# Gated causal cross-attention followed by a gated token-routed expert feed-forward layer

A Trainium2 kernel in raw Bass, and a series of changes to it. Each change is traced through the code, then its result is given.

Sixteen batches of 128 rows pass through layer normalization, causal cross-attention with 16 heads in four chunks, and a `tanh`-gated residual, all kept in `xs`. The engines run separate programs: PE does projections, scores, transposes and expert matmuls, ACT does exponentials and many PSUM copies, Vector does maxima, reciprocals, normalization and routing masks, and Pool does splits and scaling. A second phase normalizes the rows again, picks one token per group of 32 for each of 128 slots with `ctrl_sb`, and gathers the picked rows into `routed`. A third phase runs 32 experts from a ring of four `wx` buffers and scatters their results back into `xs` through `permT`. Semaphore counts order everything across engines, PSUM banks are reused by phase, and Vector orders its own `rstd` chain with `dve_step`.

## The inputs

The reference program's inputs, by name, type and shape:

~~~text
x: float32 [16, 128, 256]
ctx_1024: float32 [16, 128, 256]
g_xattn: float32 [1]
g_ffn: float32 [1]
L0_xattn_Wq: float32 [256, 256]
L0_xattn_Wk: float32 [256, 256]
L0_xattn_Wv: float32 [256, 256]
L0_xattn_Wo: float32 [256, 256]
L0_xattn_bo: float32 [256]
L0_ffn_controller: float32 [256, 32, 4]
L0_ffn_f1: float32 [256, 32, 4, 32]
L0_ffn_bias: float32 [32, 4, 32]
L0_ffn_f2: float32 [32, 4, 32, 256]
~~~

## The kernel

This version passes the check below.

~~~python
from contextlib import ExitStack
import concourse.bass as bass
from concourse import mybir
F32 = mybir.dt.float32
F32R = mybir.dt.float32r
I32 = mybir.dt.int32
BF16 = mybir.dt.bfloat16
ALU = mybir.AluOpType
ACT = mybir.ActivationFunctionType
AX_X = mybir.AxisListType.X
P = 128
NB = 16
E = 256
KH = E // P
H = 16
D = E // H
HC = 4
NC = H // HC
DP = 32
VP = 3 * D
NE, NS, F = 32, 4, 32
SLOTS = NE * NS
T = 32
NG = P // T
GROUPS = NB * NG
RING = 4
XC = 4
RSTD_STAGES = 13
EPS = 1e-5
RSQRT_SEED = float(0x5F3759DF)
NEG = -(2.0 ** 100)
def build(nc, x, ctxT, wattn, gbo, ctrl, wexp, constf, out):
    with ExitStack() as ctx:
        def sb(name, shape, dt=F32):
            return ctx.enter_context(nc.sbuf_tensor(name, shape, dt))
        def sem(name):
            return ctx.enter_context(nc.semaphore(name))
        bank = [ctx.enter_context(nc.psum_tensor(f"bank{i}", [P, 512], F32)) for i in range(8)]
        cf = sb("cf", [P, P + HC + P + NG + DP])
        ident = cf[:, 0:P]
        headmask = cf[:, P:P + HC]
        tie = cf[:, P + HC:P + HC + P]
        groupmask = cf[:, P + HC + P:P + HC + P + NG]
        mask = cf[:, P + HC + P + NG:P + HC + P + NG + DP]
        cb = sb("cb", [P, P + HC * DP], BF16)
        identb = cb[:, 0:P]
        causal = cb[:, P:P + HC * DP]
        w = sb("w", [P, 4, KH, E])
        wh = sb("wh", [P, 2, KH, E], F32R)
        wl = sb("wl", [P, 2, KH, E], F32R)
        wk, wq, WV, WO = w[:, 0], w[:, 1], 0, 1
        gb = sb("gb", [P, 2 + E])
        gates_sb, bo_sb = gb[:, 0:2], gb[:, 2:]
        tg = sb("tg", [P, 2])
        ctrl_sb = sb("ctrl_sb", [P, KH, SLOTS])
        xs = sb("xs", [P, NB, E])
        stats = sb("stats", [P, NB, 6])
        mv = sb("mv", [P, NB, 2])
        ve = sb("ve", [P, NB])
        rs = sb("rs", [P, NB])
        nt = sb("nt", [P, NB])
        warm = sb("warm", [P, 1])
        xn = sb("xn", [P, 4, E])
        xT = sb("xT", [P, KH, P])
        cTh = sb("cTh", [P, 2, KH, P], F32R)
        cTl = sb("cTl", [P, 2, KH, P], F32R)
        cT = sb("cT", [P, 2, KH, P])
        kd = sb("kd", [P, 2, KH, HC, P])
        qz = sb("qz", [P, 2, KH, 2, P])
        va = sb("va", [P, 2, H, VP])
        nmax = sb("nmax", [P, H])
        pr = sb("pr", [P, 2, HC, P])
        pT = sb("pT", [P, 2, HC * P])
        psum = sb("psum", [P, H])
        rsum = sb("rsum", [P, H])
        onTh = sb("onTh", [P, KH, P], F32R)
        onTl = sb("onTl", [P, KH, P], F32R)
        rT = sb("rT", [P, KH, P])
        rh = sb("rh", [P, 4, E], F32R)
        rl = sb("rl", [P, 4, E], F32R)
        lt = sb("lt", [P, P])
        gmax = sb("gmax", [P, NG])
        pc = sb("pc", [P, 2, P])
        permT = sb("permT", [P, NB, P])
        permb = sb("permb", [P, NG, P], F32R)
        routed = sb("routed", [P, KH, GROUPS, SLOTS])
        wx = sb("wx", [P, RING, KH * P + E + 1])
        xe = sb("xe", [P, 2, KH, NS, GROUPS])
        hb = sb("hb", [P, 2, NS, GROUPS])
        yg = sb("yg", [P, 2, KH, NG, SLOTS])
        pg = sb("pg", [P, 2, P])
        ys = sb("ys", [P, 2, NG, E])
        x_loaded = [sem(f"x_loaded{i}") for i in range(NB // XC)]
        consts_loaded = sem("consts_loaded")
        maskb_ready = sem("maskb_ready")
        small_loaded = sem("small_loaded")
        gates_loaded = sem("gates_loaded")
        w_loaded = [sem(f"w_loaded{i}") for i in range(4)]
        ctx_loaded = [sem(f"ctx_loaded{i}") for i in range(2)]
        wx_loaded = [sem(f"wx_loaded{i}") for i in range(RING)]
        stored = sem("stored")
        zeroed = sem("zeroed")
        above_ready = sem("above_ready")
        w_high = sem("w_high")
        w_ready = sem("w_ready")
        dve_step = sem("dve_step")
        act_warm = sem("act_warm")
        stats_ready = sem("stats_ready")
        tanh_ready = sem("tanh_ready")
        bo_ready = sem("bo_ready")
        xn_ready = sem("xn_ready")
        xT_done = sem("xT_done")
        xT_ready = sem("xT_ready")
        c_high = sem("c_high")
        c_ready = sem("c_ready")
        k_done = sem("k_done")
        k_ready = sem("k_ready")
        q_done = sem("q_done")
        q_ready = sem("q_ready")
        v_done = sem("v_done")
        v_ready = sem("v_ready")
        onTh_ready = sem("onTh_ready")
        onTl_ready = sem("onTl_ready")
        y_done = sem("y_done")
        xb_ready = sem("xb_ready")
        x1_ready = sem("x1_ready")
        s_done = sem("s_done")
        max_ready = sem("max_ready")
        p_ready = sem("p_ready")
        rsum_ready = sem("rsum_ready")
        pn_ready = sem("pn_ready")
        pT_done = sem("pT_done")
        pT_ready_act = sem("pT_ready_act")
        pT_ready_dve = sem("pT_ready_dve")
        av_done = sem("av_done")
        rn_ready = sem("rn_ready")
        rh_ready = sem("rh_ready")
        rl_ready = sem("rl_ready")
        rT_done = sem("rT_done")
        rT_ready = sem("rT_ready")
        lg_done = sem("lg_done")
        lt_ready = sem("lt_ready")
        gmax_ready = sem("gmax_ready")
        perm_ready = sem("perm_ready")
        pm_done = sem("pm_done")
        pm_ready = sem("pm_ready")
        d_done = sem("d_done")
        d_kept = sem("d_kept")
        xe_ready = sem("xe_ready")
        h_done = sem("h_done")
        h_ready = sem("h_ready")
        e_done = sem("e_done")
        e_kept = sem("e_kept")
        permT_kept = sem("permT_kept")
        yg_ready = sem("yg_ready")
        pg_ready = sem("pg_ready")
        yT_done = sem("yT_done")
        ys_ready = sem("ys_ready")
        c_done = sem("c_done")
        yo_ready = sem("yo_ready")
        BS, BT, BO, BK, BQ, BY = bank[0:2], bank[2], bank[3:5], bank[5], bank[6], bank[7]
        XQ = BQ[:, E:2 * E]
        block = ctx.enter_context(nc.Block())
        @block.sync
        def _(sp):
            sp.dma_start(cT[:, 0], ctxT[0]).then_inc(ctx_loaded[0], 16)
            for i in range(NB // XC):
                lo, hi = i * XC, (i + 1) * XC
                sp.dma_start(xs[:, lo:hi, :], x[lo:hi].rearrange("b s e -> s b e")).then_inc(x_loaded[i], 16)
                if i == 0:
                    sp.dma_start(cT[:, 1], ctxT[1]).then_inc(ctx_loaded[1], 16)
            sp.dma_start(ctrl_sb[:, :, :], ctrl).then_inc(small_loaded, 16)
            for r in range(RING):
                sp.dma_start(wx[:, r], wexp[r]).then_inc(wx_loaded[r], 16)
            with sp.Fori(1, NB // 2) as i:
                b = i * 2
                for k in range(2):
                    sp.wait_ge(c_ready, b + (k - 1))
                    sp.wait_ge(k_done, b + (k - 1))
                    sp.dma_start(cT[:, k], ctxT[b + k]).then_inc(ctx_loaded[k], 16)
            with sp.Fori(1, NE // RING) as i:
                e = i * RING
                for r in range(RING):
                    sp.wait_ge(e_done, e + (r - RING + 1))
                    sp.dma_start(wx[:, r], wexp[e + r]).then_inc(wx_loaded[r], 16)
            with sp.Fori(0, NB // 2) as i:
                b = i * 2
                for k in range(2):
                    sp.wait_ge(yo_ready, b + (k + 1))
                    sp.dma_start(out[b + k], xs[:, b + k, :]).then_inc(stored, 16)
            sp.wait_ge(stored, 16 * NB)
        @block.gpsimd
        def _(pool):
            pool.memset(qz[:, :, :, :, :], 0.0).then_inc(zeroed, 1)
            pool.memset(va[:, :, :, :], 0.0).then_inc(zeroed, 1)
            pool.memset(hb[:, :, :, :], 0.0).then_inc(zeroed, 1)
            pool.wait_ge(consts_loaded, 16)
            pool.tensor_copy(identb, ident).then_inc(maskb_ready, 1)
            for j in range(HC):
                pool.tensor_copy(causal[:, j * DP:(j + 1) * DP], mask).then_inc(maskb_ready, 1)
            def split_context(k, n):
                pool.wait_ge(c_high, n)
                pool.tensor_tensor(cTl[:, k], cT[:, k], cTh[:, k].bitcast(F32), ALU.subtract).then_inc(c_ready, 1)
            def bias_x(b):
                pool.wait_ge(xn_ready, b + 1)
                pool.tensor_tensor(xs[:, b, :], xs[:, b, :], bo_sb[:, :], ALU.add).then_inc(xb_ready, 1)
            def attend(b, k, first=False, final=False):
                for c in range(NC):
                    pool.wait_ge(p_ready, b * NC + (c + 1))
                    pool.wait_ge(rsum_ready, b * NC + (c + 1))
                    pool.tensor_tensor(pr[:, c % 2], pr[:, c % 2],
                                       rsum[:, c * HC:(c + 1) * HC, None].to_broadcast([P, HC, P]), ALU.mult)\
                        .then_inc(pn_ready, 1)
                    if c == 0 and not first and not final:
                        split_context(1 - k, b + 2)
                    if c == 1 and not final:
                        bias_x(b + 1)
            for k in range(2):
                split_context(k, k + 1)
            pool.wait_ge(bo_ready, 1)
            bias_x(0)
            attend(0, 0, first=True)
            with pool.Fori(0, NB // 2 - 1) as i:
                b = i * 2 + 1
                attend(b, 1)
                attend(b + 1, 0)
            attend(NB - 1, 1, final=True)
            def split_rows(b, k4):
                pool.wait_ge(rh_ready, b + 1)
                pool.tensor_tensor(rl[:, k4], xn[:, k4], rh[:, k4].bitcast(F32), ALU.subtract).then_inc(rl_ready, 1)
            def keep_perm(b, k):
                pool.wait_ge(perm_ready, b + 1)
                pool.tensor_copy(permT[:, b, :], pc[:, k, :]).then_inc(permT_kept, 1)
            for b in range(2):
                split_rows(b, b)
            with pool.Fori(0, NB // 4 - 1) as i:
                b = i * 4
                for k4 in range(4):
                    split_rows(b + (k4 + 2), (k4 + 2) % 4)
                    keep_perm(b + k4, k4 % 2)
            for k4 in range(4):
                if k4 < 2:
                    split_rows(NB - 2 + k4, k4 + 2)
                keep_perm(NB - 4 + k4, k4 % 2)
            pool.wait_ge(permT_kept, NB)
            for k in range(2):
                pool.tensor_copy(pg[:, k, :], permT[:, k, :]).then_inc(pg_ready, 1)
            with pool.Fori(1, NB // 2) as i:
                b = i * 2
                for k in range(2):
                    pool.wait_ge(c_done, b + (k - 1))
                    pool.tensor_copy(pg[:, k, :], permT[:, b + k, :]).then_inc(pg_ready, 1)
        @block.tensor
        def _(pe):
            def transpose_x(b, k):
                for h in range(KH):
                    last = pe.transpose(XQ[:, h * P:(h + 1) * P], xn[:, k, h * P:(h + 1) * P], ident)
                last.then_inc(xT_done, 1)
            def project(dst, weight, src, done):
                for o in range(KH):
                    for i in range(KH):
                        last = pe.matmul(dst[:, o * P:(o + 1) * P], weight[:, i, o * P:(o + 1) * P],
                                         src[:, i, :], start=(i == 0), stop=(i == KH - 1))
                last.then_inc(done, 1)
            def project_rows(dst, high, low, m, done):
                parts = [(src[:, i, :], wt[:, m, i, :])
                         for i in range(KH) for src, wt in ((high, wh), (low, wh), (high, wl))]
                for q, (stationary, moving) in enumerate(parts):
                    last = pe.matmul(dst[:, 0:E], stationary, moving, start=(q == 0), stop=(q == len(parts) - 1))
                last.then_inc(done, 1)
            def scores(k, c):
                bs = BS[c % 2][:, :].rearrange("p (h t) -> p h t", h=HC)
                for j in range(P // DP):
                    r = slice(j * DP, (j + 1) * DP)
                    pe.matmul(bs[r, :, r], identb[:, r], causal, start=True, stop=False,
                              tile_position=(0, j * DP), skip_group_check=True)
                for j in range(P // DP):
                    r = slice(j * DP, (j + 1) * DP)
                    last = pe.matmul(bs[r, :, 0:(j + 1) * DP], qz[:, k, c // 2, c % 2, r],
                                     kd[:, k, c // 2, :, 0:(j + 1) * DP], start=False, stop=True,
                                     tile_position=(0, j * DP), skip_group_check=True)
                last.then_inc(s_done, 1)
            def transpose_p(c):
                for j in range(HC):
                    last = pe.transpose(BT[:, j * P:(j + 1) * P], pr[:, c % 2, j, :], ident)
                last.then_inc(pT_done, 1)
            def weigh_v(k, c):
                odd = c % 2
                o = (c // 2) * P
                for j in range(HC):
                    last = pe.matmul(BO[k][j * DP:(j + 1) * DP, o:o + P], va[:, k, c * HC + j, D * (1 - odd):][:, 0:DP],
                                     pT[:, c % 2, j * P:(j + 1) * P], start=(odd == 0), stop=(odd == 1),
                                     tile_position=(0, j * DP), skip_group_check=True)
                last.then_inc(av_done, 1)
            def attend(b, k, first=False, second=False, third=False, final=False):
                for c in range(NC):
                    n = b * NC + c
                    if c == 0:
                        pe.wait_ge(q_ready, b + 1)
                        pe.wait_ge(k_ready, b + 1)
                    if not first or c >= 2:
                        pe.wait_ge(p_ready, n - 1)
                    scores(k, c)
                    if not first or c == 3:
                        if c == 0 or c == 3:
                            pe.wait_ge(pT_ready_dve, 2 * b + (0 if c == 0 else 1))
                        else:
                            pe.wait_ge(pT_ready_act, 2 * b + (c - 2))
                        if c == 3:
                            pe.wait_ge(v_ready, b + 1)
                            if not first and not second:
                                pe.wait_ge(onTl_ready, b - 1)
                        weigh_v(k if c == 3 else 1 - k, (c - 3) % NC)
                    if not first or c >= 2:
                        pe.wait_ge(pn_ready, n - 1)
                        transpose_p((c - 2) % NC)
                    if c == 0 and not final:
                        pe.wait_ge(c_high, b + 2)
                        pe.wait_ge(v_ready, b + 1)
                        project(BK, wk, cT[:, 1 - k], k_done)
                    if c == 1 and not first and not second:
                        pe.wait_ge(onTl_ready, b - 1)
                        if not third:
                            pe.wait_ge(x1_ready, b - 2)
                        project_rows(BY, onTh, onTl, WO, y_done)
                    if c == 1 and not final:
                        pe.wait_ge(xn_ready, b + 2)
                        transpose_x(b, 0)
                    if c == 2 and not final:
                        pe.wait_ge(xT_ready, b + 2)
                        project(BQ, wq, xT, q_done)
                    if c == 3:
                        if not final:
                            pe.wait_ge(k_ready, b + 2)
                            pe.wait_ge(c_ready, b + 2)
                            project_rows(BK, cTh[:, 1 - k], cTl[:, 1 - k], WV, v_done)
            pe.wait_ge(w_loaded[0], 16)
            pe.wait_ge(c_high, 1)
            project(BK, wk, cT[:, 0], k_done)
            pe.wait_ge(consts_loaded, 16)
            pe.wait_ge(xn_ready, 1)
            transpose_x(0, 0)
            pe.wait_ge(w_loaded[1], 16)
            pe.wait_ge(xT_ready, 1)
            project(BQ, wq, xT, q_done)
            pe.wait_ge(w_ready, 1)
            pe.wait_ge(c_ready, 1)
            pe.wait_ge(k_ready, 1)
            project_rows(BK, cTh[:, 0], cTl[:, 0], WV, v_done)
            pe.wait_ge(maskb_ready, 1 + HC)
            pe.wait_ge(above_ready, 2)
            attend(0, 0, first=True)
            pe.wait_ge(w_ready, 2)
            attend(1, 1, second=True)
            attend(2, 0, third=True)
            with pe.Fori(1, (NB - 1) // 2) as i:
                b = i * 2 + 1
                attend(b, 1)
                attend(b + 1, 0)
            attend(NB - 1, 1, final=True)
            pe.wait_ge(pT_ready_dve, 2 * NB)
            weigh_v(1, 1)
            pe.wait_ge(pn_ready, NB * NC - 1)
            transpose_p(2)
            pe.wait_ge(onTl_ready, NB - 1)
            pe.wait_ge(x1_ready, NB - 2)
            project_rows(BY, onTh, onTl, WO, y_done)
            pe.wait_ge(pT_ready_act, 2 * NB - 1)
            weigh_v(1, 2)
            pe.wait_ge(pn_ready, NB * NC)
            transpose_p(3)
            pe.wait_ge(pT_ready_act, 2 * NB)
            weigh_v(1, 3)
            pe.wait_ge(onTl_ready, NB)
            pe.wait_ge(x1_ready, NB - 1)
            project_rows(BY, onTh, onTl, WO, y_done)
            BR, BL, BP = bank[0], bank[1], bank[2]
            BD = ((bank[3], bank[4]), (bank[5], bank[6]))
            def transpose_r(k4):
                for h in range(KH):
                    last = pe.transpose(BR[:, h * P:(h + 1) * P], xn[:, k4, h * P:(h + 1) * P], ident)
                last.then_inc(rT_done, 1)
            def logits():
                for h in range(KH):
                    last = pe.matmul(BL[:, 0:P], ctrl_sb[:, h, :], rT[:, h, :], start=(h == 0), stop=(h == KH - 1))
                last.then_inc(lg_done, 1)
            def route(b, k4, first=False, early=False, left=NB):
                k = k4 % 2
                pe.wait_ge(perm_ready, b + 1)
                if not first:
                    pe.wait_ge(pm_ready, b)
                pe.transpose(BP[:, 0:P], pc[:, k, :], ident).then_inc(pm_done, 1)
                if left > 1:
                    pe.wait_ge(rT_ready, b + 2)
                    pe.wait_ge(lt_ready, b + 1)
                    logits()
                if left > 2:
                    pe.wait_ge(rn_ready, b + 3)
                    transpose_r((k4 + 2) % 4)
                pe.wait_ge(pm_ready, b + 1)
                pe.wait_ge(rl_ready, b + 1)
                if not early:
                    pe.wait_ge(d_kept, b - 1)
                for h in range(KH):
                    for q, part in enumerate((rh, rl)):
                        last = pe.matmul(BD[k][h][:, :], part[:, k4, h * P:(h + 1) * P],
                                         permb[:, :, :].rearrange("p g s -> p (g s)"), start=(q == 0), stop=(q == 1))
                last.then_inc(d_done, 1)
            pe.wait_ge(small_loaded, 16)
            pe.wait_ge(rn_ready, 1)
            transpose_r(0)
            pe.wait_ge(rT_ready, 1)
            logits()
            pe.wait_ge(rn_ready, 2)
            transpose_r(1)
            for b in range(4):
                route(b, b, first=(b == 0), early=(b < 2))
            with pe.Fori(1, (NB - 4) // 4) as i:
                b = i * 4
                for k4 in range(4):
                    route(b + k4, k4)
            for k4 in range(4):
                route(NB - 4 + k4, k4, left=4 - k4)
            BH, BE = bank[0:2], bank[2:4]
            def expert_in(k4):
                k = k4 % 2
                for s in range(NS):
                    for h in range(KH):
                        last = pe.matmul(BH[k][s * F:(s + 1) * F, 0:GROUPS],
                                         wx[:, k4, h * P + s * F:h * P + (s + 1) * F], xe[:, k, h, s, :],
                                         start=(h == 0), stop=(h == KH - 1), tile_position=(0, s * F))
                last.then_inc(h_done, 1)
            def expert_out(k4):
                k = k4 % 2
                for h in range(KH):
                    last = pe.matmul(BE[k][:, h * E:(h + 1) * E], wx[:, k4, KH * P + h * P:KH * P + (h + 1) * P],
                                     hb[:, k].rearrange("p s g -> p (s g)"), start=True, stop=True)
                last.then_inc(e_done, 1)
            def expert(e, k4, loads, first=False, final=False):
                if not final:
                    pe.wait_ge(wx_loaded[(k4 + 1) % 4], loads)
                    pe.wait_ge(xe_ready, e + 2)
                    if not first:
                        pe.wait_ge(h_ready, e)
                    expert_in((k4 + 1) % 4)
                pe.wait_ge(h_ready, e + 1)
                if not isinstance(e, int) or e >= 2:
                    pe.wait_ge(e_kept, e - 1)
                expert_out(k4)
            pe.wait_ge(d_kept, NB)
            pe.wait_ge(wx_loaded[0], 16)
            pe.wait_ge(xe_ready, 1)
            expert_in(0)
            for e in range(4):
                expert(e, e, 16 if e < 3 else 32, first=(e == 0))
            with pe.Fori(1, (NE - 4) // 4) as i:
                e = i * 4
                for k4 in range(4):
                    expert(e + k4, k4, e * 4 + (16 if k4 < 3 else 32))
            for k4 in range(4):
                expert(NE - 4 + k4, k4, 16 * (NE // 4), final=(k4 == 3))
            BY2, BC = (bank[4:6], bank[6:8]), bank[0:2]
            def transpose_y(k):
                for g in range(NG):
                    for h in range(KH):
                        o = (g % 2) * E + h * P
                        last = pe.transpose(BY2[k][g // 2][:, o:o + P], yg[:, k, h, g, :], ident)
                last.then_inc(yT_done, 1)
            def combine(b, k, early=False, final=False):
                if not final:
                    pe.wait_ge(yg_ready, b + 2)
                    if not isinstance(b, int) or b >= 1:
                        pe.wait_ge(ys_ready, b)
                    transpose_y(1 - k)
                pe.wait_ge(ys_ready, b + 1)
                pe.wait_ge(pg_ready, b + 1)
                if not early:
                    pe.wait_ge(yo_ready, b - 1)
                for g in range(NG):
                    last = pe.matmul(BC[k][g * T:(g + 1) * T, 0:E], pg[:, k, g * T:(g + 1) * T],
                                     ys[:, k, g, :], start=True, stop=True, tile_position=(0, g * T))
                last.then_inc(c_done, 1)
            pe.wait_ge(e_kept, NE)
            pe.wait_ge(yg_ready, 1)
            transpose_y(0)
            combine(0, 0, early=True)
            combine(1, 1, early=True)
            with pe.Fori(1, (NB - 2) // 2) as i:
                b = i * 2
                for k in range(2):
                    combine(b + k, k)
            combine(NB - 2, 0)
            combine(NB - 1, 1, final=True)
        @block.scalar
        def _(act):
            act.dma_start(w[:, 0], wattn[:, 0]).then_inc(w_loaded[0], 16)
            act.dma_start(cf[:, :], constf).then_inc(consts_loaded, 16)
            act.dma_start(w[:, 1], wattn[:, 1]).then_inc(w_loaded[1], 16)
            act.wait_ge(act_warm, 1)
            act.activation(warm[:, :], warm[:, :], ACT.Exp)
            act.dma_start(gb[:, :], gbo).then_inc(gates_loaded, 16)
            for i in range(2, 4):
                act.dma_start(w[:, i], wattn[:, i]).then_inc(w_loaded[i], 16)
            def keep_q(k):
                for r in range(2):
                    last = act.activation(qz[64 * r:64 * r + 64, k, :, r, :],
                                          BQ[64 * r:64 * r + 64, 0:E].rearrange("p (h t) -> p h t", h=KH),
                                          ACT.Copy, scale=float(D) ** -0.5)
                last.then_inc(q_ready, 1)
            def keep_v(k):
                act.activation(va[:, k, :, D:2 * D], BK[:, 0:E].rearrange("p (h d) -> p h d", h=H), ACT.Copy)\
                    .then_inc(v_ready, 1)
            def keep_pT(c):
                act.activation(pT[:, c % 2, :], BT[:, :], ACT.Copy).then_inc(pT_ready_act, 1)
            def keep_onT(k):
                act.activation(onTh[:, :, :], BO[k][:, 0:E].rearrange("p (h t) -> p h t", h=KH), ACT.Copy)\
                    .then_inc(onTh_ready, 1)
            def context_high(k):
                act.activation(cTh[:, k], cT[:, k], ACT.Copy).then_inc(c_high, 1)
            def softmax(b, k, loads=None, first=False, second=False, final=False):
                for c in range(NC):
                    n = b * NC + c
                    if not first or c >= 2:
                        act.wait_ge(pT_done, n - 1)
                    if c < 2 and not first:
                        keep_pT(c)
                    act.wait_ge(max_ready, n + 1)
                    for j in range(HC):
                        last = act.activation(pr[:, c % 2, j, :], BS[c % 2][:, j * P:(j + 1) * P], ACT.Exp,
                                              bias=nmax[:, c * HC + j:c * HC + j + 1],
                                              accum_out=psum[:, c * HC + j:c * HC + j + 1])
                    last.then_inc(p_ready, 1)
                    if c == 0 and loads is not None:
                        act.wait_ge(ctx_loaded[k], loads)
                        context_high(k)
                    if c == 2 and not final:
                        act.wait_ge(q_done, b + 2)
                        keep_q(1 - k)
                    if c == 3:
                        if not final:
                            act.wait_ge(v_done, b + 2)
                            keep_v(1 - k)
                        if not first:
                            act.wait_ge(av_done, b * NC)
                            if not second:
                                act.wait_ge(y_done, b - 1)
                            keep_onT(1 - k)
            for k in range(2):
                act.wait_ge(ctx_loaded[k], 16)
                context_high(k)
            act.wait_ge(gates_loaded, 16)
            act.activation(tg[:, :], gates_sb[:, :], ACT.Tanh).then_inc(tanh_ready, 1)
            act.wait_ge(q_done, 1)
            act.wait_ge(zeroed, 2)
            keep_q(0)
            act.wait_ge(v_done, 1)
            keep_v(0)
            softmax(0, 0, 32, first=True)
            softmax(1, 1, 32, second=True)
            softmax(2, 0, 48)
            with act.Fori(1, NB // 2 - 2) as i:
                b = i * 2 + 1
                for k in range(2):
                    softmax(b + k, 1 - k, i * 16 + (32 + 16 * k))
            softmax(NB - 3, 1, 16 * (NB // 2))
            softmax(NB - 2, 0)
            softmax(NB - 1, 1, final=True)
            act.wait_ge(pT_done, NB * NC - 1)
            keep_pT(0)
            act.wait_ge(pT_done, NB * NC)
            keep_pT(1)
            act.wait_ge(av_done, NB * NC)
            act.wait_ge(y_done, NB - 1)
            keep_onT(1)
            def keep_r():
                act.activation(rT[:, :, :], bank[0][:, 0:E].rearrange("p (h t) -> p h t", h=KH), ACT.Copy)\
                    .then_inc(rT_ready, 1)
            def keep_d(b, k):
                act.wait_ge(d_done, b + 1)
                for h in range(KH):
                    last = act.activation(routed[:, h, bass.ds(b * NG, NG), :],
                                          bank[3 + 2 * k + h][:, :].rearrange("p (g s) -> p g s", g=NG), ACT.Copy)
                last.then_inc(d_kept, 1)
            def rows_high(b, k4):
                act.wait_ge(rn_ready, b + 1)
                act.activation(rh[:, k4], xn[:, k4], ACT.Copy).then_inc(rh_ready, 1)
            def route(b, k4, left=NB):
                if left > 2:
                    rows_high(b + 2, (k4 + 2) % 4)
                    act.wait_ge(rT_done, b + 3)
                    keep_r()
                keep_d(b, k4 % 2)
            for b in range(2):
                rows_high(b, b)
                act.wait_ge(rT_done, b + 1)
                keep_r()
            with act.Fori(0, NB // 4 - 1) as i:
                b = i * 4
                for k4 in range(4):
                    route(b + k4, k4)
            for k4 in range(4):
                route(NB - 4 + k4, k4, left=4 - k4)
            with act.Fori(0, NE // 2) as i:
                e = i * 2
                for k in range(2):
                    act.wait_ge(e_done, e + (k + 1))
                    act.activation(routed[:, :, :, bass.ds((e + k) * NS, NS)],
                                   bank[2 + k][:, :].rearrange("p (h s g) -> p h g s", h=KH, s=NS), ACT.Copy)\
                        .then_inc(e_kept, 1)
            with act.Fori(0, NB // 2) as i:
                b = i * 2
                for k in range(2):
                    act.wait_ge(yT_done, b + (k + 1))
                    for q in range(2):
                        last = act.activation(ys[:, k, 2 * q:2 * q + 2, :],
                                              bank[4 + 2 * k + q][:, :].rearrange("p (g e) -> p g e", g=2), ACT.Copy)
                    last.then_inc(ys_ready, 1)
        @block.vector
        def _(dve):
            steps = [0]
            def step(ins):
                steps[0] += 1
                ins.then_inc(dve_step, 1)
            def rstd(stage, lo, hi):
                m, q, v, y, t = mv[:, lo:hi, 0], mv[:, lo:hi, 1], ve[:, lo:hi], rs[:, lo:hi], nt[:, lo:hi]
                if stage > 0:
                    dve.wait_ge(dve_step, steps[0])
                if stage == 0:
                    dve.tensor_tensor(m, stats[:, lo:hi, 1], stats[:, lo:hi, 4], ALU.add)
                    dve.tensor_tensor(q, stats[:, lo:hi, 1], stats[:, lo:hi, 4], ALU.subtract)
                    step(dve.tensor_tensor(v, stats[:, lo:hi, 2], stats[:, lo:hi, 5], ALU.add))
                elif stage == 1:
                    dve.tensor_scalar(m, m, 0.5, None, ALU.mult)
                    dve.tensor_scalar(v, v, 1.0 / E, EPS, ALU.mult, ALU.add)
                    step(dve.tensor_tensor(q, q, q, ALU.mult))
                elif stage == 2:
                    step(dve.scalar_tensor_tensor(v, q, 0.25, v, ALU.mult, ALU.add))
                elif stage == 3:
                    dve.tensor_scalar(y.bitcast(I32), v.bitcast(I32), -0.5, RSQRT_SEED, ALU.mult, ALU.add)
                    step(dve.tensor_scalar(q, v, -0.5, None, ALU.mult))
                elif stage % 3 == 1:
                    step(dve.tensor_tensor(t, q, y, ALU.mult))
                elif stage % 3 == 2:
                    step(dve.tensor_tensor(t, t, y, ALU.mult))
                else:
                    step(dve.scalar_tensor_tensor(y, t, 1.5, y, ALU.add, ALU.mult))
            def rstd_ready():
                dve.wait_ge(dve_step, steps[0])
            def statistics(lo, hi):
                for b in range(lo, hi):
                    if b == lo or b % XC == 0:
                        dve.wait_ge(x_loaded[b // XC], 16)
                    last = dve.bn_stats(stats[:, b, :], xs[:, b, :])
                step(last)
            dve.memset(warm[:, :], 0.0).then_inc(act_warm, 1)
            for c in range(2):
                dve.memset(BS[c][:, :], NEG).then_inc(above_ready, 1)
            statistics(0, XC)
            rstd_ready()
            for stage in range(RSTD_STAGES):
                rstd(stage, 0, XC)
            rstd_ready()
            def split_weight(m):
                dve.wait_ge(w_loaded[2 + m], 16)
                dve.tensor_copy(wh[:, m], w[:, 2 + m]).then_inc(w_high, 1)
                dve.wait_ge(w_high, m + 1)
                dve.tensor_tensor(wl[:, m], w[:, 2 + m], wh[:, m].bitcast(F32), ALU.subtract).then_inc(w_ready, 1)
            def normalize(b, k, ready):
                dve.tensor_scalar(xn[:, k, :], xs[:, b, :], mv[:, b, 0:1], rs[:, bass.ds(b, 1)],
                                  ALU.subtract, ALU.mult).then_inc(ready, 1)
            def keep_k(k, h):
                return dve.tensor_tensor(kd[:, k, h], BK[:, None, h * P:(h + 1) * P].to_broadcast([P, HC, P]),
                                         headmask[:, :, None].to_broadcast([P, HC, P]), ALU.mult)
            def keep_x(b):
                dve.wait_ge(xT_done, b + 1)
                dve.tensor_copy(xT[:, :, :], XQ.rearrange("p (h t) -> p h t", h=KH)).then_inc(xT_ready, 1)
            def inverse_sums(n, c):
                dve.wait_ge(p_ready, n + 1)
                dve.reciprocal(rsum[:, c * HC:(c + 1) * HC], psum[:, c * HC:(c + 1) * HC]).then_inc(rsum_ready, 1)
            def low_part(b, k):
                dve.wait_ge(onTh_ready, b + 1)
                dve.tensor_tensor(onTl[:, :, :], BO[k][:, 0:E].rearrange("p (h t) -> p h t", h=KH),
                                  onTh[:, :, :].bitcast(F32), ALU.subtract).then_inc(onTl_ready, 1)
            def residual(b):
                dve.scalar_tensor_tensor(xs[:, b, :], BY[:, 0:E], tg[:, 0:1], xs[:, b, :], ALU.mult, ALU.add)\
                    .then_inc(x1_ready, 1)
            def keep_pT(c):
                dve.tensor_copy(pT[:, c % 2, :], BT[:, :]).then_inc(pT_ready_dve, 1)
            def attend(b, k, first=False, second=False, last_but_one=False, final=False, rows=None):
                late = not first and not second
                for c in range(NC):
                    n = b * NC + c
                    dve.wait_ge(s_done, n + 1)
                    dve.tensor_reduce(nmax[:, c * HC:(c + 1) * HC], BS[c % 2][:, :].rearrange("p (j t) -> p j t", j=HC),
                                      AX_X, ALU.max, negate=True).then_inc(max_ready, 1)
                    if rows is not None:
                        rstd(3 * c, *rows)
                    if not first or c >= 1:
                        inverse_sums(n - 1, (c - 1) % NC)
                    if rows is not None:
                        rstd(3 * c + 1, *rows)
                    if c == 0 and late:
                        low_part(b - 2, k)
                    if c >= 2:
                        dve.wait_ge(pT_done, n - 1)
                        keep_pT(c)
                    if c == 0 and not final:
                        dve.wait_ge(k_done, b + 2)
                        keep_k(1 - k, 0)
                    if c == 1 and not final:
                        keep_k(1 - k, 1).then_inc(k_ready, 1)
                        keep_x(b + 1)
                    if rows is not None:
                        rstd(3 * c + 2, *rows)
                    if first:
                        statistics(XC + 3 * c, XC + 3 * (c + 1))
                    if c == 2 and late:
                        dve.wait_ge(y_done, b - 1)
                        dve.wait_ge(xb_ready, b - 1)
                        residual(b - 2)
                        dve.wait_ge(x1_ready, b - 1)
                        dve.bn_stats(stats[:, b - 2, :], xs[:, b - 2, :]).then_inc(stats_ready, 1)
                    if c == 3 and rows is not None:
                        rstd(RSTD_STAGES - 1, *rows)
                    if c == 3 and not final and not last_but_one:
                        normalize(b + 2, 0, xn_ready)
            normalize(0, 0, xn_ready)
            dve.wait_ge(consts_loaded, 16)
            dve.wait_ge(k_done, 1)
            keep_k(0, 0)
            keep_k(0, 1).then_inc(k_ready, 1)
            keep_x(0)
            split_weight(0)
            normalize(1, 0, xn_ready)
            dve.wait_ge(gates_loaded, 16)
            dve.wait_ge(tanh_ready, 1)
            dve.tensor_scalar(bo_sb[:, :], bo_sb[:, :], tg[:, 0:1], None, ALU.mult).then_inc(bo_ready, 1)
            split_weight(1)
            attend(0, 0, first=True)
            rstd_ready()
            attend(1, 1, second=True, rows=(XC, NB))
            rstd_ready()
            attend(2, 0)
            attend(3, 1)
            with dve.Fori(2, (NB - 2) // 2) as i:
                b = i * 2
                for k in range(2):
                    attend(b + k, k)
            attend(NB - 2, 0, last_but_one=True)
            dve.wait_ge(stats_ready, NB - 3)
            attend(NB - 1, 1, final=True, rows=(0, NB - 3))
            inverse_sums(NB * NC - 1, NC - 1)
            low_part(NB - 2, 0)
            def finish_attention(b):
                dve.wait_ge(y_done, b + 1)
                dve.wait_ge(xb_ready, b + 1)
                residual(b)
                dve.wait_ge(x1_ready, b + 1)
                dve.bn_stats(stats[:, b, :], xs[:, b, :]).then_inc(stats_ready, 1)
            finish_attention(NB - 2)
            rstd_ready()
            normalize(0, 0, rn_ready)
            low_part(NB - 1, 1)
            for b in range(1, 3):
                normalize(b, b, rn_ready)
            finish_attention(NB - 1)
            lg = lt[:, :].rearrange("p (g t) -> p g t", g=NG)
            def add_ramp(b):
                dve.wait_ge(lg_done, b + 1)
                dve.tensor_tensor(lt[:, :], bank[1][:, 0:P], tie, ALU.add).then_inc(lt_ready, 1)
            def pick(b, k, early):
                dve.wait_ge(lt_ready, b + 1)
                dve.tensor_reduce(gmax[:, :], lg, AX_X, ALU.max).then_inc(gmax_ready, 1)
                dve.wait_ge(gmax_ready, b + 1)
                if not early:
                    dve.wait_ge(permT_kept, b - 1)
                dve.tensor_tensor(pc[:, k, :].rearrange("p (g t) -> p g t", g=NG), lg,
                                  gmax[:, :, None].to_broadcast([P, NG, T]), ALU.is_equal).then_inc(perm_ready, 1)
            def spread(b):
                dve.wait_ge(pm_done, b + 1)
                dve.tensor_tensor(permb[:, :, :], bank[2][:, None, 0:P].to_broadcast([P, NG, P]),
                                  groupmask[:, :, None].to_broadcast([P, NG, P]), ALU.mult).then_inc(pm_ready, 1)
            def route(b, k4, early=False, left=NB, stages=()):
                spread(b)
                for stage in stages[:2]:
                    rstd(stage, NB - 3, NB)
                if left > 1:
                    add_ramp(b + 1)
                if left > 3:
                    normalize(b + 3, (k4 + 3) % 4, rn_ready)
                for stage in stages[2:]:
                    rstd(stage, NB - 3, NB)
                if left > 1:
                    pick(b + 1, (k4 + 1) % 2, early)
            add_ramp(0)
            pick(0, 0, True)
            dve.wait_ge(stats_ready, NB)
            for b in range(4):
                route(b, b, early=(b == 0), stages=range(4 * b, min(4 * b + 4, RSTD_STAGES)))
            rstd_ready()
            with dve.Fori(1, (NB - 4) // 4) as i:
                b = i * 4
                for k4 in range(4):
                    route(b + k4, k4)
            for k4 in range(4):
                route(NB - 4 + k4, k4, left=4 - k4)
            def stage(e, k):
                dve.tensor_copy(xe[:, k].rearrange("p h s g -> p h g s"),
                                routed[:, :, :, bass.ds(e * NS, NS)]).then_inc(xe_ready, 1)
            def hidden(e, k4, loads=None, early=False, left=NE):
                k = k4 % 2
                if not early:
                    dve.wait_ge(e_done, e - 1)
                dve.wait_ge(wx_loaded[k4], loads)
                dve.wait_ge(h_done, e + 1)
                for s in range(NS):
                    r = slice(s * F, (s + 1) * F)
                    last = dve.tensor_scalar(hb[r, k, s, :], bank[k][r, 0:GROUPS], wx[r, k4, KH * P + E:],
                                             0.0, ALU.add, ALU.max)
                last.then_inc(h_ready, 1)
                if left > 2:
                    stage(e + 2, k)
            dve.wait_ge(d_kept, NB)
            stage(0, 0)
            stage(1, 1)
            dve.wait_ge(zeroed, 3)
            for e in range(4):
                hidden(e, e, 16, early=(e < 2))
            with dve.Fori(1, NE // 4 - 1) as i:
                e = i * 4
                for k4 in range(4):
                    hidden(e + k4, k4, i * 16 + 16)
            for k4 in range(4):
                hidden(NE - 4 + k4, k4, 16 * (NE // 4), left=4 - k4)
            def stage_y(b, k):
                dve.tensor_copy(yg[:, k], routed[:, :, bass.ds(b * NG, NG), :]).then_inc(yg_ready, 1)
            def finish(b, k):
                dve.wait_ge(c_done, b + 1)
                dve.scalar_tensor_tensor(xs[:, b, :], bank[k][:, 0:E], tg[:, 1:2], xs[:, b, :], ALU.mult, ALU.add)\
                    .then_inc(yo_ready, 1)
            dve.wait_ge(e_kept, NE)
            stage_y(0, 0)
            stage_y(1, 1)
            for k in range(2):
                dve.wait_ge(yT_done, k + 1)
                stage_y(k + 2, k)
                finish(k, k)
            with dve.Fori(1, (NB - 2) // 2) as i:
                b = i * 2
                for k in range(2):
                    dve.wait_ge(yT_done, b + (k + 1))
                    stage_y(b + (k + 2), k)
                    finish(b + k, k)
            for k in range(2):
                finish(NB - 2 + k, k)
def constants():
    import numpy as np
    rows = np.arange(P)
    ident = np.eye(P, dtype=np.float32)
    heads = ((rows[:, None] // D) % HC == np.arange(HC)[None, :]).astype(np.float32)
    step = np.arange(T, dtype=np.float32) * (np.float32(1e-6) / np.float32(T - 1))
    ramp = np.broadcast_to(np.tile(step, NG)[None, :], (P, P))
    groups = (rows[:, None] // T == np.arange(NG)[None, :]).astype(np.float32)
    mask = np.where(np.arange(DP)[None, :] <= rows[:, None] % DP, 0.0, NEG).astype(np.float32)
    return np.concatenate([ident, heads, ramp, groups, mask], axis=1)
def kernel(**inputs):
    import numpy as _np
    import concourse.bacc as _bacc
    from concourse import mybir as _mybir
    from concourse.bass_utils import run_bass_kernel_spmd as _run
    a = {name: _np.asarray(v) for name, v in inputs.items()}
    def halves(m):
        return m.reshape(KH, P, -1).transpose(1, 0, 2)
    wo = a["L0_xattn_Wo"].T.reshape(KH, NC // KH, HC, D, E).transpose(0, 2, 1, 3, 4).reshape(E, E)
    f1 = a["L0_ffn_f1"].reshape(KH, P, NE, NS * F).transpose(2, 1, 0, 3).reshape(NE, P, KH * NS * F)
    f2 = a["L0_ffn_f2"].reshape(NE, NS * F, E)
    laid = {
        "x": a["x"],
        "ctxT": a["ctx_1024"].reshape(NB, P, KH, P).transpose(0, 3, 2, 1),
        "wattn": _np.stack([halves(m) for m in [a["L0_xattn_" + n].T for n in ("Wk", "Wq", "Wv")] + [wo]], axis=1),
        "gbo": _np.broadcast_to(_np.concatenate([a["g_xattn"], a["g_ffn"], a["L0_xattn_bo"]]), (P, 2 + E)),
        "ctrl": halves(a["L0_ffn_controller"].reshape(E, SLOTS)),
        "wexp": _np.concatenate([f1, f2, a["L0_ffn_bias"].reshape(NE, NS * F, 1)], axis=2),
        "constf": constants(),
    }
    nc = _bacc.Bacc("TRN2", target_bir_lowering=False, num_devices=1)
    arrays, args = {}, []
    for name, v in laid.items():
        v = _np.ascontiguousarray(v)
        arrays[f"in_{name}_dram"] = v
        args.append(nc.dram_tensor(f"in_{name}_dram", v.shape, _mybir.dt.from_np(v.dtype), kind="ExternalInput").ap())
    args.append(nc.dram_tensor("out_0_dram", (NB, P, E), F32, kind="ExternalOutput").ap())
    build(nc, *args)
    r = _run(nc, [arrays], core_ids=[0])
    return r.results[0]["out_0_dram"]
~~~

## The check

Each version is built for the chip and then run in the instruction-level simulator with its race detector on. The run must end, and the outputs must be finite and agree with the reference within bounds. A version can fail by a data race (a PSUM bank conflict among them), a semaphore race, a deadlock, NaN or inf, wrong values, a read of memory that it has not written, or a refusal by the build. The simulator fills memory that was never written with NaN and refuses most reads of bytes that still belong to an earlier tile.

## Change 1, to the kernel above

~~~diff
--- before.py
+++ after.py
@@ -501,6 +501,9 @@
             act.dma_start(gb[:, :], gbo).then_inc(gates_loaded, 16)
             for i in range(2, 4):
                 act.dma_start(w[:, i], wattn[:, i]).then_inc(w_loaded[i], 16)
+            def keep_x():
+                act.activation(xT[:, :, :], XQ.rearrange("p (h t) -> p h t", h=KH), ACT.Copy)\
+                    .then_inc(xT_ready, 1)
             def keep_q(k):
                 for r in range(2):
                     last = act.activation(qz[64 * r:64 * r + 64, k, :, r, :],
@@ -533,23 +536,28 @@
                     if c == 0 and loads is not None:
                         act.wait_ge(ctx_loaded[k], loads)
                         context_high(k)
+                    if c == 1 and not final:
+                        act.wait_ge(xT_done, b + 2)
+                        keep_x()
                     if c == 2 and not final:
                         act.wait_ge(q_done, b + 2)
                         keep_q(1 - k)
                     if c == 3:
-                        if not final:
-                            act.wait_ge(v_done, b + 2)
-                            keep_v(1 - k)
                         if not first:
                             act.wait_ge(av_done, b * NC)
                             if not second:
                                 act.wait_ge(y_done, b - 1)
                             keep_onT(1 - k)
+                        if not final:
+                            act.wait_ge(v_done, b + 2)
+                            keep_v(1 - k)
             for k in range(2):
                 act.wait_ge(ctx_loaded[k], 16)
                 context_high(k)
             act.wait_ge(gates_loaded, 16)
             act.activation(tg[:, :], gates_sb[:, :], ACT.Tanh).then_inc(tanh_ready, 1)
+            act.wait_ge(xT_done, 1)
+            keep_x()
             act.wait_ge(q_done, 1)
             act.wait_ge(zeroed, 2)
             keep_q(0)
@@ -671,9 +679,6 @@
             def keep_k(k, h):
                 return dve.tensor_tensor(kd[:, k, h], BK[:, None, h * P:(h + 1) * P].to_broadcast([P, HC, P]),
                                          headmask[:, :, None].to_broadcast([P, HC, P]), ALU.mult)
-            def keep_x(b):
-                dve.wait_ge(xT_done, b + 1)
-                dve.tensor_copy(xT[:, :, :], XQ.rearrange("p (h t) -> p h t", h=KH)).then_inc(xT_ready, 1)
             def inverse_sums(n, c):
                 dve.wait_ge(p_ready, n + 1)
                 dve.reciprocal(rsum[:, c * HC:(c + 1) * HC], psum[:, c * HC:(c + 1) * HC]).then_inc(rsum_ready, 1)
@@ -709,7 +714,6 @@
                         keep_k(1 - k, 0)
                     if c == 1 and not final:
                         keep_k(1 - k, 1).then_inc(k_ready, 1)
-                        keep_x(b + 1)
                     if rows is not None:
                         rstd(3 * c + 2, *rows)
                     if first:
@@ -723,14 +727,15 @@
                     if c == 3 and rows is not None:
                         rstd(RSTD_STAGES - 1, *rows)
                     if c == 3 and not final and not last_but_one:
+                        dve.wait_ge(xT_done, b + 2)
                         normalize(b + 2, 0, xn_ready)
             normalize(0, 0, xn_ready)
             dve.wait_ge(consts_loaded, 16)
             dve.wait_ge(k_done, 1)
             keep_k(0, 0)
             keep_k(0, 1).then_inc(k_ready, 1)
-            keep_x(0)
             split_weight(0)
+            dve.wait_ge(xT_done, 1)
             normalize(1, 0, xn_ready)
             dve.wait_ge(gates_loaded, 16)
             dve.wait_ge(tanh_ready, 1)
~~~

The copy of `XQ` into `xT` moves from Vector to ACT, `keep_onT` goes ahead of `keep_v`, and Vector waits on `xT_done` before `normalize`. Two things are to be checked: whether ACT's waits on `xT_done`, `av_done`, `y_done` and `v_done` can all be met in their new order, and whether `xn[:, 0]` is rewritten only after `transpose_x` has read it.

In `softmax(b, ...)` ACT waits for `xT_done` at b + 2 at `c == 1`, then at `c == 3` for `av_done` at 4b, `y_done` at b - 1 and `v_done` at b + 2. PE's `attend(b, ...)` produces `y_done` and `xT_done` at `c == 1`, the last `weigh_v` of batch b - 1 at `c == 2`, and the V projection at `c == 3`. From ACT these need `pT_ready_act` 2b and `p_ready` 4b + 2, both issued before `keep_x()`; `xT_ready` b + 2 from `keep_x()` itself; and `q_ready` b + 1, `v_ready` b + 1, `onTh_ready` b - 1 and `c_high` b + 2 from `softmax(b - 1)`, or for b = 0 from the calls ahead of `softmax(0, ...)`. Every one precedes the wait it serves, so the new order can be met.

`transpose_x` adds one to `xT_done` per batch, on its second transpose. The Trainium skill's TensorE page states that matmuls complete in program order, so the count covers both halves. `normalize(b + 2, 0, xn_ready)` waits for b + 2, the transpose of batch b + 1, and `normalize(1, 0, xn_ready)` waits for 1. `normalize(0, 0, rn_ready)` follows a wait for `y_done` 15, which PE produces after its last `transpose_x`.

Verdict: it passes the check.

Result: the version passed the check.

## Change 2, to the kernel above

~~~diff
--- before.py
+++ after.py
@@ -713,7 +713,9 @@
                     if rows is not None:
                         rstd(3 * c + 2, *rows)
                     if first:
-                        statistics(XC + 3 * c, XC + 3 * (c + 1))
+                        statistics(XC + c, XC + c + 1)
+                    if second:
+                        statistics(2 * XC + 2 * c, 2 * XC + 2 * (c + 1))
                     if c == 2 and late:
                         dve.wait_ge(y_done, b - 1)
                         dve.wait_ge(xb_ready, b - 1)
@@ -738,10 +740,11 @@
             split_weight(1)
             attend(0, 0, first=True)
             rstd_ready()
-            attend(1, 1, second=True, rows=(XC, NB))
+            attend(1, 1, second=True, rows=(XC, 2 * XC))
             rstd_ready()
             attend(2, 0)
-            attend(3, 1)
+            attend(3, 1, rows=(2 * XC, NB))
+            rstd_ready()
             with dve.Fori(2, (NB - 2) // 2) as i:
                 b = i * 2
                 for k in range(2):
~~~

Statistics of rows 4 to 15 are spread over the first two `attend` calls, and `rstd` runs over `(XC, 2 * XC)` in the second and `(2 * XC, NB)` in the fourth. Two things are to be checked: whether each `rstd` stage 0 reads only `stats` rows already complete, and whether the `rs` and `mv` rows each `normalize` reads are final by then.

`attend(0, 0, first=True)` writes `stats` rows 4 to 7, one per `c`, and each call adds a `dve_step`. The `rstd_ready()` behind it waits for all steps so far, so stage 0 over `(4, 8)` in `attend(1, ...)` finds four complete rows. `attend(1, ...)` writes rows 8 to 15, two per `c`, with the step on the second `bn_stats`; the PSUM page of the Trainium skill gives Vector's queue as strict FIFO, so the step stands for both. The `rstd_ready()` after it covers the step of rows 14 and 15, two batches ahead of stage 0 over `(8, 16)` in `attend(3, ...)`.

Each run with `rows` issues stages 0 to 11 as `3 * c`, `3 * c + 1`, `3 * c + 2` and stage 12 at `c == 3`, so all 13 are done. `attend(b, ...)` calls `normalize(b + 2, 0, xn_ready)`. Batches 0 and 1 use rows 2 and 3, final before the loop. Batches 2 to 5 use rows 4 to 7, final after the `rstd_ready()` behind `attend(1, ...)`. Row 8 is first used in `attend(6, ...)`, inside the `Fori` that follows the `rstd_ready()` behind `attend(3, ...)`.

Verdict: it passes the check.

Result: the version passed the check.

## Change 3, on top of change 1

~~~diff
--- before.py
+++ after.py
@@ -727,7 +727,6 @@
                     if c == 3 and rows is not None:
                         rstd(RSTD_STAGES - 1, *rows)
                     if c == 3 and not final and not last_but_one:
-                        dve.wait_ge(xT_done, b + 2)
                         normalize(b + 2, 0, xn_ready)
             normalize(0, 0, xn_ready)
             dve.wait_ge(consts_loaded, 16)
~~~

Vector's wait on `xT_done` before `normalize(b + 2, 0, xn_ready)` in `attend` is removed, while the one before `normalize(1, 0, xn_ready)` stays. Two things are to be checked: whether `transpose_x` for batch `b + 1` has finished reading `xn[:, 0]` before that `normalize` overwrites it, and whether the last `transpose_x` is ordered before `normalize(0, 0, rn_ready)`.

In PE's `attend(b, ...)`, `transpose_x(b, 0)` reads `xn[:, 0]` at `c == 1` and brings `xT_done` to b + 2. ACT waits for that count before `keep_x()`, which brings `xT_ready` to b + 2. At `c == 2` PE waits for `xT_ready` b + 2, and only then goes on to `scores(k, 3)`, which brings `s_done` to 4b + 4. Vector opens `c == 3` with `dve.wait_ge(s_done, n + 1)`, where n + 1 is 4b + 4, and `normalize(b + 2, 0, xn_ready)` comes later in the same iteration. Through `s_done` the read is finished before the overwrite. PE's two transposes are covered together, since the Trainium skill's TensorE page has matmuls complete in program order.

The last `transpose_x` is in `attend(NB - 2, 0)`, because `final` skips it. Vector's `attend(NB - 2, 0, last_but_one=True)` does not normalize, yet its `c == 3` wait for `s_done` 60 closes the same chain with `xT_ready` 16. `normalize(0, 0, rn_ready)` is issued after that whole call and after `attend(NB - 1, ...)`, so it is ordered too.

Verdict: it passes the check.

Result: the version passed the check.
